# A change to a kernel

A Trainium2 kernel in raw Bass. Each change is traced through the code before it is run; then its result is given, and at the end why.

## The inputs

The reference program's inputs, by name, type and shape:

~~~text
x: float32 [8, 64, 512]
ctx_4096: float32 [8, 1601, 512]
L0_xattn_Wq_d: float32 [512, 64]
L0_xattn_W_qk: float32 [64, 512]
L0_xattn_Wkv_d: float32 [512, 32]
L0_xattn_Wv_u: float32 [32, 512]
L0_attn_freqs_cos: float32 [1, 64]
L0_attn_freqs_sin: float32 [1, 64]
L0_attn_wq: float32 [4096, 512]
L0_attn_wk: float32 [1024, 512]
L0_attn_wv: float32 [1024, 512]
L0_attn_wo: float32 [512, 4096]
L0_attn_k_cache: float32 [128, 32, 8, 128]
L0_attn_v_cache: float32 [128, 32, 8, 128]
L0_attn_block_idx: int32 [16]
L0_ffn_w1: float32 [1792, 512]
L0_ffn_mean_w1: float32 [1792, 512]
L0_ffn_w2: float32 [512, 1792]
L0_ffn_mean_w2: float32 [512, 1792]
L0_ffn_w3: float32 [1792, 512]
L0_ffn_mean_w3: float32 [1792, 512]
~~~

## The kernel

This version passes the check below. Parts that the changes do not touch are left out, as marked.

~~~python
from contextlib import ExitStack
import concourse.bass as bass
from concourse import mybir
F32 = mybir.dt.float32
F32R = mybir.dt.float32r
I32 = mybir.dt.int32
ALU = mybir.AluOpType
ACT = mybir.ActivationFunctionType
AX = mybir.AxisListType
P = 128
BANK = 512
BATCH, SEQ, DIM = 8, 64, 512
TOK = BATCH * SEQ
TT = TOK // P
DC = DIM // P
EPS = 1e-5
XH, LQ, LKV, XHD = 16, 64, 32, 32
NCTX = 1601
FULL = NCTX // P
TAIL = NCTX - FULL * P
KT = FULL + 1
XQ = XH * SEQ
QTILES = XQ // P
GROUPS = P // LKV
PER_GROUP = FULL // GROUPS
MAIN = PER_GROUP * P
SHIFT = 3 * LKV
# ... lines 28 to 30 left out
NH, NKV, HD = 32, 8, 128
REP = NH // NKV
BLOCK, NBLK, TOPK = 32, 128, 16
NSEL = TOPK * BLOCK
ST = NSEL // P
KEYS = NSEL + SEQ
HALF = KEYS // 2
GSCALE = float(HD) ** -0.5
INTER = 1792
CH = INTER // P
# ... lines 41 to 47 stand in the diff
    eng.wait_ge(sem, count)
def stand_alone(eng, core):
    eng.wait_ge(core.first_stage, 1)
class Core:
    def __init__(self, nc, ctx, arg, out):
        self.nc, self.ctx, self.arg, self.out = nc, ctx, arg, out
        self.address = {}
        self.psum = ctx.enter_context(nc.psum_tensor("psum", [P, 8, BANK], F32))
# ... lines 56 to 59 left out
        self.cache = self.sb("cache", [P, 2, ST, NKV * HD])
# ... lines 61 to 63 left out
    def sb(self, name, shape, dt=F32, ctx=None):
        self.address[name] = (self.nc.sbuf_base + 31) // 32 * 32
        return (ctx or self.ctx).enter_context(self.nc.sbuf_tensor(name, shape, dt))
    def over(self, name, shape, dt, old, skip=0):
        return self.nc.alloc_sbuf_tensor_at(name, shape, dt, offset=self.address[old] + skip)
    def sem(self, name, ctx=None):
        return (ctx or self.ctx).enter_context(self.nc.semaphore(name))
class LayerNorm:
    def __init__(self, core, name, ctx, parts=None, exact=None, exact_tokens=0, first_bank=0, normed=None, banks=None):
        self.core, self.parts, self.exact, self.exact_tokens, self.first_bank = core, parts, exact, exact_tokens, first_bank
# ... lines 74 to 90 left out
    def bank(self, j):
# ... lines 92 to 163 left out
    def tile_low(self, dve, j):
        dve.wait_ge(self.s_high, j + 1)
        cols = slice(j * P, (j + 1) * P)
# ... lines 167 to 187 left out
    def low_parts(self, dve):
        for j in range(TT):
            dve.wait_ge(self.s_tr, j + 1)
            dve.wait_ge(self.s_high, j + 1)
            cols = slice(j * P, (j + 1) * P)
# ... lines 193 to 195 left out
    ctx = core.arg["ctx"]
# ... lines 197 to 199 left out
    ctx = core.arg["ctx"]
    for c in range(DC):
        sp.dma_start(ctx_t[0][:, c, :], ctx[0:1, :, c, :].rearrange("a p n -> (a p) n")).then_inc(done[c], 16)
def gather_cache(core, sp, index):
    keys_by_feature = core.cache[:, 0].rearrange("p t c -> p (t c)")
    width = NKV * BLOCK
    for n in range(TOPK):
# ... lines 207 to 209 left out
        rows = slice((n * BLOCK) % P, (n * BLOCK) % P + BLOCK)
# ... lines 211 to 222 left out
def load_ffn_weights(core, raw, done, sp, c):
    for k, pair in enumerate((("w1", "mean_w1"), ("w3", "mean_w3"), ("w2", "mean_w2"))):
        for i, name in enumerate(pair):
            sp.dma_start(raw[:, k, i, :], core.arg[name][c * P:(c + 1) * P, :]).then_inc(done, 16)
PIECES = 4
PIECE_KEYS = 402
PIECE_AT = (0, 400, 800, NCTX - PIECE_KEYS)
# ... lines 230 to 245 stand in the diff
NORM1_BANK = (2, 3, 6, 7)
LATENT_BANK = (2, 3)
# ... lines 248 to 256 stand in the diff
def tiles_of(u):
    return range(2 * u, min(2 * u + 2, KT))
def cross_attention(core, w, own):
    nc, arg, psum = core.nc, core.arg, core.psum
    ctx_t = w["ctx_t"]
    index = core.sb("index", [1, TOPK], I32, ctx=own)
    c_parts = core.sb("c_parts", [P, C_WIDTH], ctx=own)
# ... lines 264 to 271 stand in the diff
    ones, c_nat, c_t, max_row, q_t, wv_u = (w[k] for k in ("ones", "c_nat", "c_t", "max_row", "q_t", "wv_u"))
    xn_t = core.over("xn_t", [P, DC, TOK], F32, "prob_sums0")
    normed = core.over("norm1_normed", [P, TT, DIM], F32, "prob_sums2")
    w_qk = core.over("w_qk", [2 * LQ, XH // 2, 2, LKV], F32, "prob_sums4")
# ... lines 276 to 308 left out
    s_kh = core.sem("first_keys_high_done", own)
    s_kl = core.sem("first_keys_low_done", own)
# ... lines 311 to 313 left out
    s_max = core.sem("max_part_done", own)
# ... lines 315 to 318 left out
    s_exp = core.sem("probs_done", own)
    s_add = core.sem("prob_pairs_summed", own)
    s_pv = core.sem("probs_used", own)
    s_den = core.sem("prob_sums_used", own)
# ... lines 323 to 325 left out
    s_rd = core.sem("den_inverted", own)
# ... lines 327 to 339 stand in the diff
        at, bank = 2 * LKV * odd, QUERY_BANK[j]
        return psum[at:at + rows, bank:bank + 2, :].rearrange("p k (h b n) -> p b (k h) n", b=2, n=SEQ)
    def query_rows(j, odd, first, last):
        return q_t[first:last, 2 * j:2 * j + 2, odd:XH:2, :]
    def key_pieces():
        bank = COMPRESS_BANK[0]
# ... lines 346 to 354 left out
    with nc.Block() as block:
        @block.sync
        def _(sp):
# ... lines 358 to 383 left out
            for b in range(2, BATCH):
                place_keys(b)
                if b + 2 < BATCH:
                    sp.wait_ge(s_c, b + 1)
                    load_context(core, ctx_t, sp, b + 2, b % 2)
            sp.wait_ge(s_idx, 16)
# ... lines 390 to 404 stand in the diff
                pool.wait_ge(s_chi, b + 1)
                wait(pool, s_ct, 16 * C_COPIES * (b - 1))
                pool.tensor_tensor(c_low[:, :], c_parts[:, :], c_high[:, :], ALU.subtract).then_inc(s_clo, 1)
# ... lines 408 to 440 left out
            for j in range(1, TT):
# ... lines 442 to 447 left out
                for odd in range(2):
                    pool.tensor_tensor(query_rows(j, odd, 2 * LKV, SHIFT), query_copy(j, odd),
                                       query_rows(j, odd, 0, LKV), ALU.subtract).then_inc(s_qlo[1], 1)
            pool.wait_ge(s_q, TT)
            pool.wait_ge(s_qlo[1], 2 * (TT - 1))
# ... lines 453 to 460 stand in the diff
                    compressed_low(b + 3)
        @block.tensor
        def _(pe):
            def compress(b, parts=range(DC + 1)):
                bank = COMPRESS_BANK[b]
                if parts[0] == 0:
                    if b == 1:
                        pe.wait_ge(s_cqsb, 2)
                    elif b == 2:
                        pe.wait_ge(s_max, MAXIMA * (b - 1) + 1)
                    elif b > 2:
                        pe.wait_ge(s_max, MAXIMA * (b - 1) - 1)
                    if b > 0:
                        pe.wait_ge(s_ctx[b % 2], 16 * (b // 2 + b % 2))
                for c in parts:
                    if b == 0 and c < DC:
                        pe.wait_ge(s_ctx0[c], 16)
                    for g in range(GROUPS if c < DC else 0):
                        pe.matmul(psum[g * LKV:(g + 1) * LKV, bank, 0:MAIN], w["wkv_d"][:, c, :],
                                  ctx_t[b % 2][:, c, g * MAIN:(g + 1) * MAIN], start=(c == 0), stop=(c == DC - 1))
                if parts[-1] == DC:
                    for c in range(DC):
                        for g in range(GROUPS):
                            mm = pe.matmul(psum[g * LKV:(g + 1) * LKV, bank, MAIN:C_WIDTH], w["wkv_d"][:, c, :],
                                           ctx_t[b % 2][:, c, FULL * P:NCTX], start=(c == 0), stop=(c == DC - 1))
                    mm.then_inc(s_c, 1)
            def natural(b):
                bank = NATURAL_BANK[b]
                pe.wait_ge(s_cp, b + 1)
                if b == 1:
                    pe.wait_ge(s_cnat, 1)
                for i in range(PER_GROUP):
                    pe.transpose(psum[:, bank, i * P:(i + 1) * P], c_parts[:, i * P:(i + 1) * P], core.ident[:, :])
                pe.transpose(psum[0:TAIL, bank, MAIN:MAIN + LKV], c_parts[0:LKV, MAIN:C_WIDTH],
# ... lines 495 to 503 stand in the diff
                if i == 0:
                    pe.wait_ge(s_qhi, 2 * (b // 2 + 1))
# ... lines 506 to 514 stand in the diff
                        pe.wait_ge(s_cnat, b + 2)
                elif i == 3 and b == 1:
                    pe.wait_ge(s_cnat, 3)
# ... lines 518 to 524 stand in the diff
                                   q_t[0:SHIFT, b, 2 * qt:2 * qt + 2, :].rearrange("p h n -> p (h n)"),
                                   c_t[0:SHIFT, b % 3, at:at + PIECE_KEYS], start=True, stop=True)
                mm.then_inc(s_sa, 1)
# ... lines 528 to 533 left out
            def scores(b, t):
                lhs = c_t[0:STACK, b % 3, t * P:t * P + rows_of(t)]
                rhs = q_t[0:STACK, b, :, :].rearrange("p h n -> p (h n)")
                for half in range(2):
                    n = HALVES * b + 2 * t + half
                    wait(pe, s_exp, n - SCORE_BANKS + 1)
                    if t == 0 and half == 0:
# ... lines 541 to 582 stand in the diff
                    pe.wait_ge(s_max, MAXIMA * (b + 2) + 1)
                elif b + 1 < BATCH:
                    pe.wait_ge(s_shift, BATCH)
                else:
                    pe.wait_ge(s_mix, b)
                pe.wait_ge(s_u, 2 * (b + 1))
                pe.wait_ge(s_d, 2 * (b + 1))
                for j in range(XH // 2):
                    for half in range(2):
                        mm = pe.matmul(psum[half * SEQ:(half + 1) * SEQ, MIX_BANK, j * OW:(j + 1) * OW],
                                       u_all[:, half, j * SEQ:(j + 1) * SEQ], wv_u[:, half * (XH // 2) + j, :],
                                       start=True, stop=True)
                mm.then_inc(s_o, 1)
# ... lines 596 to 604 left out
            def queries(j):
# ... lines 606 to 616 left out
                for h in range(0, XH // 2, 2):
                    for r in range(2):
                        rows = slice(r * LQ, (r + 1) * LQ)
# ... lines 620 to 627 left out
            for j in range(1, TT):
# ... lines 629 to 638 stand in the diff
                    natural(1)
# ... lines 640 to 645 left out
            scores(0, 0)
# ... lines 647 to 684 stand in the diff
            def exponential(b, t):
                rows = rows_of(t)
                for half in range(2):
# ... lines 688 to 695 stand in the diff
                act.wait_ge(s_c, b + 1)
                wait(act, s_nat, b)
                wait(act, s_clo, b - 1)
                act.activation(c_parts[:, :], psum[:, COMPRESS_BANK[b], 0:C_WIDTH], ACT.Copy).then_inc(s_cp, 1)
            def compressed_high(b):
                act.wait_ge(s_cp, b + 1)
                wait(act, s_ct, 16 * C_COPIES * (b - 1))
                if b == 1:
                    act.wait_ge(s_kl, GROUPS + 1)
# ... lines 705 to 716 left out
            def latent_copied(k):
                a, b = ((0, P), (P, TOK))[k]
                act.wait_ge(s_cq, k + 1)
                act.activation(cq_t[:, a:b], psum[:, LATENT_BANK[k], 0:b - a], ACT.Copy).then_inc(s_cqsb, 1)
# ... lines 721 to 731 left out
            def first_keys():
                act.wait_ge(s_c, 1)
                act.activation(c_high[:, :], psum[:, COMPRESS_BANK[0], 0:C_WIDTH], ACT.Copy).then_inc(s_chi, 1)
# ... lines 735 to 741 stand in the diff
            norm.tile_exact(act, 0)
            norm.rest_root(act)
            latent_copied(0)
            queries_high(0)
# ... lines 746 to 752 stand in the diff
            act.activation(warm[:, :], ones[:, 0:1], ACT.Exp)
# ... lines 754 to 759 left out
            for b in range(BATCH):
# ... lines 761 to 771 left out
                if b + 3 < BATCH:
                    compressed_high(b + 3)
            copy_den(BATCH - 1)
        @block.vector
# ... lines 776 to 782 stand in the diff
                dve.tensor_reduce(max_part[:, qt, pair:pair + 1], psum[:, bank:bank + 2, 0:PIECE_KEYS],
                                  AX.XY, ALU.max).then_inc(s_max, 1)
            def negate_max(b):
                dve.wait_ge(s_max, MAXIMA * (b + 1))
                wait(dve, s_mt, b)
                dve.tensor_reduce(max_row[:, :, SHIFT], max_part[:, :, :], AX.X, ALU.max,
                                  negate=True).then_inc(s_neg, 1)
# ... lines 790 to 802 stand in the diff
                                    psum[half * 2 * LKV:(half + 1) * 2 * LKV, U_BANK, :]).then_inc(s_u, 1)
            def update_x(b):
                rows = slice((b % 2) * SEQ, (b % 2 + 1) * SEQ)
# ... lines 806 to 809 left out
                wait(dve, s_x, b // 2)
                for half in range(2):
                    at = slice(half * SEQ, (half + 1) * SEQ)
# ... lines 813 to 838 left out
            for odd in range(2):
                dve.wait_ge(s_qhi, odd + 1)
                dve.tensor_tensor(query_rows(0, odd, 2 * LKV, SHIFT), query_bank(0, odd, LKV),
                                  query_rows(0, odd, 0, LKV), ALU.subtract).then_inc(s_qlo[0], 1)
            dve.wait_ge(s_chi, 1)
            for n, (rows, bank, cols, keys) in enumerate(key_pieces()):
                dve.wait_ge(s_kh, n + 1 if n < GROUPS - 1 else GROUPS + 1)
                dve.tensor_tensor(c_t[LKV:2 * LKV, 0, keys], psum[rows, bank, cols], c_high[rows, cols],
                                  ALU.subtract).then_inc(s_kl, 1)
            dve.wait_ge(s_kl, GROUPS + 1)
            dve.wait_ge(s_kh, GROUPS + 1)
# ... lines 850 to 856 stand in the diff
            dve.wait_ge(s_rest, 2)
            negate_max(0)
            rope_matrix()
            for b in range(BATCH):
                lead = b + 1 < BATCH
# ... lines 862 to 867 left out
                if lead:
                    negate_max(b + 1)
                else:
# ... lines 871 to 879 stand in the diff
def rotated_keys(core, own, norm, kv, qo, xe, k_high, k_low, v_new):
    nc, arg, psum = core.nc, core.arg, core.psum
    kv_t, s_w = kv["by_feature"], kv["in"]
    selected = core.cache[:, 0].rearrange("p t c -> p (t c)").rearrange("p (n g k) -> p n g k", n=TOPK, g=NKV)
# ... lines 884 to 979 left out
def head_bank(i):
    return 6 + i % 2
def turn_bank(qt):
    return 4 + qt % 2
def attention_and_ffn(core, own, qo, raw0, xh, xl, k_high, k_low, v_sel, v_new):
    nc, arg, psum = core.nc, core.arg, core.psum
# ... lines 986 to 990 left out
    probs = core.sb("head_probs", [P, TT, KEYS], ctx=own)
# ... lines 992 to 1006 left out
    def over(name, shape, dtype, old, skip=0):
        return nc.alloc_sbuf_tensor_at(name, shape, dtype, offset=core.address[old] + skip)
    rows = 4 * DIM
# ... lines 1010 to 1019 left out
    ones = core.sb("ones", [P, P], ctx=own)
# ... lines 1021 to 1028 stand in the diff
    s_raw = [core.sem(f"ffn_raw_in{i}", own) for i in range(SLOTS)]
    s_ones = core.sem("ones_ready", own)
    s_tot = core.sem("abs_summed", own)
    s_all = core.sem("abs_spread", own)
    s_co = core.sem("coeff_ready", own)
# ... lines 1034 to 1046 left out
    wnames = (("w1", "mean_w1"), ("w3", "mean_w3"), ("w2", "mean_w2"))
    flat = {n: arg[n].rearrange("r c -> (r c)").rearrange("(p f) -> p f", p=P) for pair in wnames for n in pair}
# ... lines 1049 to 1056 left out
    def run(eng, head):
# ... lines 1058 to 1062 left out
        for i in range(REP):
            head(NKV - 1, i, True, True, i < REP - 1)
    with nc.Block() as block:
# ... lines 1066 to 1080 stand in the diff
                    wait(sp, s["wol"], REP * (g - 1) + i + 1)
                    load_output_weight(core, qo, sp, g, i)
            for c in range(1, CH):
                if c < SLOTS:
                    sp.wait_ge(s["s"], TT * NH)
# ... lines 1086 to 1096 left out
        def _(pe):
# ... lines 1098 to 1103 left out
                    mm.then_inc(s["q"], 1)
            def score(g, n, qt):
# ... lines 1106 to 1111 stand in the diff
                    for step, (a, b) in enumerate(PASSES):
                        mm = pe.matmul(psum[:, bank, 0:HALF], q_t[a][:, qt * P:(qt + 1) * P],
                                       (k_high, k_low)[b][:, keys], start=(step == 0), stop=(step == 2))
                mm.then_inc(s["s"], 1)
            def turn_probs(g, i, qt):
                last = REP * g + i - 1
                bank = psum[:, turn_bank(qt), :]
                pe.wait_ge(s["norm"], TT * last + qt + 1)
# ... lines 1120 to 1132 left out
            def mix(i, last):
                bank = psum[:, head_bank(i), :]
                pe.wait_ge(s["taill"], last + 1)
                pe.wait_ge(s["th"], TT * (last + 1))
                for t in range(ST):
                    pe.matmul(bank, value[0][:, t, :], probs_t[0][:, t, :], start=(t == 0), stop=False)
                pe.matmul(bank, value[0][:, ST, :], probs_t[0][:, ST, :], start=False, stop=False)
                pe.wait_ge(s["vl"], 2 * ((last // REP) + 1) if isinstance(last, int) else vl_at[0])
                pe.matmul(bank, value[1][:, ST, :], probs_t[0][:, ST, :], start=False, stop=False)
                for t in range(ST):
                    pe.matmul(bank, value[1][:, t, :], probs_t[0][:, t, :], start=False, stop=False)
                pe.wait_ge(s["tl"], TT * (last + 1))
                for t in range(ST):
                    mm = pe.matmul(bank, value[0][:, t, :], probs_t[1][:, t, :],
                                   start=False, stop=(t == ST - 1))
                mm.then_inc(s["pv"], 1)
            def output(g, qt):
                bank = psum[:, turn_bank(qt), :]
# ... lines 1151 to 1162 left out
            def head(g, i, this, last, nxt):
                n = REP * g + i
                vl_at[0] = 2 * g + (2 if i else 0)
                for qt in range(TT):
# ... lines 1167 to 1171 left out
                    if last:
                        if qt == 0:
                            pe.wait_ge(s["ql"], n + 1)
# ... lines 1175 to 1179 left out
                if last:
                    mix(i, n - 1)
# ... lines 1182 to 1194 stand in the diff
                    pe.wait_ge(s["tl"], TT * (NH - 1) + qt - 1)
                else:
                    pe.wait_ge(s["exp"], TT * NH)
# ... lines 1198 to 1272 left out
        def _(act):
            flat_high = wq_t[0][:, :, :].rearrange("p c d -> p (c d)")
            def query_weight_high(g, i):
                act.wait_ge(wq_in[i], 16 * (g + 1))
                act.activation(flat_high, wq_nat[:, i, :], ACT.Copy).then_inc(s["wqh"], 1)
            def queries_high(i, n):
                act.wait_ge(s["q"], n + 1)
                act.activation(q_t[0][:, :], psum[:, head_bank(i), :], ACT.Copy).then_inc(s["qh"], 1)
            def head(g, i, this, last, nxt):
                n = REP * g + i
# ... lines 1283 to 1290 stand in the diff
                    act.wait_ge(s["tt"], n)
                    act.activation(probs_t[0][0:SEQ, ST, :], psum[0:SEQ, head_bank(i), :], ACT.Copy).then_inc(s["tailh"], 1)
# ... lines 1293 to 1298 left out
                    query_weight_high(g + (i + 2) // REP, (i + 2) % REP)
# ... lines 1300 to 1317 stand in the diff
                wait(act, s["pt"], TT * (n - 1) + qt + 1)
                act.activation(probs[:, qt, :].rearrange("p (a k) -> p a k", a=2),
                               psum[:, 2 * (qt % 2):2 * (qt % 2) + 2, 0:HALF],
# ... lines 1321 to 1391 left out
        def _(dve):
            def query_weight_low(g, i):
                dve.wait_ge(s["wqh"], REP * g + i + 1)
                dve.tensor_tensor(flat_wq(1), wq_nat[:, i, :], flat_wq(0), ALU.subtract).then_inc(s["wql"], 1)
            def queries_low(i, n):
                dve.wait_ge(s["qh"], n + 1)
                dve.tensor_tensor(q_t[1][:, :], psum[:, head_bank(i), :], q_t[0][:, :], ALU.subtract).then_inc(s["ql"], 1)
# ... lines 1399 to 1415 left out
            def invert(n, qt):
                dve.wait_ge(s["exp"], TT * n + qt + 1)
                wait(dve, s["norm"], TT * (n - 1) + qt + 1)
                dve.reciprocal(rden[:, qt:qt + 1], den[:, qt:qt + 1]).then_inc(s["rd"], 1)
            def output_weight_low(g, i):
                dve.wait_ge(s["woh"], REP * g + i + 1)
                dve.tensor_tensor(wo_t[1][:, i, :], wo_nat[:, i, :], wo_t[0][:, i, :],
                                  ALU.subtract).then_inc(s["wol"], 1)
            def head(g, i, this, last, nxt):
                n = REP * g + i
# ... lines 1426 to 1431 stand in the diff
                                          AX.XY, ALU.max, negate=True).then_inc(s["max"], 1)
# ... lines 1433 to 1456 left out
                    values_low(g)
# ... lines 1458 to 1467 stand in the diff
                                  ALU.subtract).then_inc(s["taill"], 1)
            def add_output(g, qt, bank):
                dve.wait_ge(s["o"], TT * (g - 1) + qt + 1)
                dve.tensor_tensor(core.x[:, qt, :], psum[:, bank, :],
                                  core.x[:, qt, :], ALU.add).then_inc(s["xo"], 1)
# ... lines 1473 to 1537 left out
        def _(pool):
            def values(g):
                pool.tensor_copy(value[0][:, 0:ST, :], v_sel[:, :, bass.ds(g * HD, HD)]).then_inc(s["vh"], 1)
                pool.tensor_copy(value[0][:, ST, :],
                                 v_new[:, bass.ds(g, 1), :].rearrange("p a d -> p (a d)")).then_inc(s["vh"], 1)
            def head(g, i, this, last, nxt):
# ... lines 1544 to 1546 left out
                for qt in range(TT):
# ... lines 1548 to 1570 stand in the diff
                    pool.wait_ge(norm.s_norm, TT)
                wait(pool, s_wl, 3 * (c - 1) if c > 2 else 0)
                pool.tensor_tensor(quant_of(c), raw[c % SLOTS][:, :, 0, :], raw[c % SLOTS][:, :, 1, :],
# ... lines 1574 to 1584 stand in the diff
def layer(nc, out, **arg):
    with ExitStack() as ctx:
        core = Core(nc, ctx, arg, out)
# ... lines 1588 to 1593 left out
                "ones": core.sb("ones_by_latent", [P, LKV], ctx=own),
                "c_nat": core.sb("c_nat", [P, 3, KT, LKV], ctx=own),
                "c_t": core.sb("c_t", [P, 3, KT * P], F32R, ctx=own),
# ... lines 1597 to 1671 left out
~~~

## The check

Each version is built for the chip and then run in the instruction-level simulator with its race detector on. The run must end, and the outputs must be finite and agree with the reference within bounds. A version can fail by a data race, a semaphore race, a deadlock, NaN or inf, wrong values, a read of memory that it has not written, or a refusal by the build. The simulator fills memory that was never written with NaN and refuses most reads of bytes that still belong to an earlier tile. The race detector takes semaphore waits and drains, with what follows from them, as order. Queue order serves between TensorE's matmuls and transposes, except in the row-tile case below; on another engine it does not order a compute instruction's write after an earlier compute instruction's read, whatever the distance. It also counts as data races, when nothing orders them, two engines on one PSUM bank and 32-partition quadrant, reads included; two matmuls from different row tiles of one tiling mode into one bank and quadrant; and two Pool instructions in which different Q7 cores both read or both write the same 16 partitions, the cores being counted from each operand's start partition. A wait on an engine's compute instruction covers its earlier compute instructions. Most reads of SBUF or PSUM bytes last written under another tensor's name are refused, padding included.

## Change 1, to the kernel above

~~~diff
--- before.py
+++ after.py
@@ -41,7 +41,7 @@
 SLOTS = 3
 PASSES = ((0, 0), (0, 1), (1, 0))
 WSIZE = INTER * DIM
-PIECE = WSIZE // P // (NH - REP)
+PIECE = WSIZE // P // (NKV - 1)
 def wait(eng, sem, count):
     if isinstance(count, int) and count <= 0:
         return
@@ -230,16 +230,26 @@
 PAIRS = PIECES // 2
 MAXIMA = PAIRS * QTILES
 UNITS = (KT + 1) // 2
-ADDS = KT // 2
+VISITS = (UNITS + 1) // 2
+RING, SUMS = 8, 6
 HALVES = 2 * KT
 SCORE_BANKS = 3
 U_BANK = 3
 C_COPIES = 3 * (GROUPS + 1)
 C_WIDTH = MAIN + TAIL
-SUM_OF = {1: 0, 2: 0, 3: 0, 5: 1, 6: 1, 7: 1, 9: 2, 10: 2, 11: 2, 12: 2}
-SUMMED = len(SUM_OF)
-def sums_after(t):
-    return sum(1 for i in SUM_OF if i <= t) + (t + 1 in SUM_OF and t not in SUM_OF)
+STEADY = ((0, 1, 2, 3), (4, 5, 6, 7), (8, 9, 10, 11, 12))
+FEWER = ((0, 1, 2), (3, 4, 5), (6, 7), (8, 9), (10, 11, 12))
+FEWEST = ((0, 1, 2), (3, 4), (5, 6), (7, 8), (9, 10), (11,), (12,))
+GROUPED = (STEADY,) * (BATCH - 3) + (FEWER, FEWER, FEWEST)
+def adds_of(b):
+    return [(t, n, t == tiles[1]) for n, tiles in enumerate(GROUPED[b]) for t in tiles[1:]]
+def adds_before(b):
+    return sum(len(adds_of(i)) for i in range(b))
+def adds_through(b, t):
+    done = [i + 1 for i, (at, n, first) in enumerate(adds_of(b)) if t == at or (first and t == GROUPED[b][n][0])]
+    return adds_before(b) + done[0] if done else 0
+def sum_number(b, n):
+    return sum(1 for i in range(b) for tiles in GROUPED[i] if len(tiles) > 1) + n
 COMPRESS_BANK = (4, 3, 6) + (4,) * (BATCH - 3)
 NATURAL_BANK = (2, 2, 7) + (5,) * (BATCH - 3)
 TURN_BANK, DEN_BANK, MIX_BANK = 6, 4, 6
@@ -248,9 +258,9 @@
 QUERY_BANK = (0, 0, 0, 2)
 QUERIES_AT = {8: 2, 11: 3}
 CONTEXT_AT = {2: (0,), 3: (1,), 4: (2,), 5: (3,), 6: (DC,)}
-def max_bank(i):
-    if i < 2:
-        return (6, 4)[i]
+def max_bank(b, i):
+    if b == 0 or i < 2:
+        return (6, 4)[i % 2]
     return (4, 6)[i % 2]
 def rows_of(t):
     return P if t < FULL else TAIL
@@ -264,8 +274,8 @@
     c_high = core.sb("c_high", [P, C_WIDTH], F32R, ctx=own)
     c_low = core.sb("c_low", [P, C_WIDTH], F32R, ctx=own)
     max_part = core.sb("max_part", [P, QTILES, PAIRS], ctx=own)
-    probs = [core.sb(f"probs{i}", [P, XQ], ctx=own) for i in range(4)]
-    sums = [core.sb(f"prob_sums{i}", [P, XQ], ctx=own) for i in range(ADDS)]
+    sums = [core.sb(f"prob_sums{i}", [P, XQ], ctx=own) for i in range(SUMS)]
+    probs = [core.sb(f"probs{i}", [P, XQ], ctx=own) for i in range(RING)]
     u_all = core.sb("u_all", [P, 2, BANK], ctx=own)
     rden = core.sb("rden", [P, XH // 2], ctx=own)
     mixed = core.sb("mixed", [P, XH, XHD], ctx=own)
@@ -327,13 +337,20 @@
     s_mix = core.sem("mix_scaled", own)
     s_x = core.sem("x_updated", own)
     def prob_buffer(b, t):
-        return probs[(KT * b + t) % 4]
-    def units_done(b, t):
-        g = KT * b + t - 4
-        return (g // KT) * UNITS + (g % KT) // 2 + 1 if g >= 0 else 0
-    def pairs_summed(b, t):
-        g = KT * b + t - 4
-        return (g // KT) * SUMMED + sums_after(g % KT) if g >= 0 else 0
+        return probs[(KT * b + t) % RING]
+    def tile_before(b, t):
+        return divmod(KT * b + t - RING, KT)
+    def visits_done(b, t):
+        a, n = tile_before(b, t)
+        return VISITS * a + n // 4 + 1 if a >= 0 else 0
+    def tile_summed(b, t):
+        a, n = tile_before(b, t)
+        return adds_through(a, n) if a >= 0 else 0
+    def sum_buffer(b, n):
+        return sums[sum_number(b, n) % SUMS]
+    def sum_freed(b, n):
+        old = sum_number(b, n) - SUMS
+        return sum(1 for i in range(BATCH) if sum_number(i, 0) <= old)
     def query_copy(j, odd):
         return sums[(2 * (j - 1) + odd) % 4][0:LKV, :].rearrange("p (b h n) -> p b h n", b=2, h=XH // 2)
     def query_bank(j, odd, rows):
@@ -390,15 +407,14 @@
             gather_cache(core, sp, index)
         @block.gpsimd
         def _(pool):
-            def add_tile(b, t):
+            def add_tile(b, t, n, first):
                 rows = slice(0, rows_of(t))
-                total = sums[3 * (b % 2) + SUM_OF[t]]
-                first = t - 1 not in SUM_OF
+                total = sum_buffer(b, n)
                 pool.wait_ge(s_exp, HALVES * b + 2 * t + 2)
                 if first:
-                    wait(pool, s_den, b - 1)
+                    wait(pool, s_den, sum_freed(b, n))
                 else:
-                    pool.wait_ge(s_add, SUMMED * b + sums_after(t) - 1)
+                    pool.wait_ge(s_add, adds_through(b, t) - 1)
                 pool.tensor_tensor(total[rows, :], (prob_buffer(b, t - 1) if first else total)[rows, :],
                                    prob_buffer(b, t)[rows, :], ALU.add).then_inc(s_add, 1)
             def compressed_low(b):
@@ -453,8 +469,8 @@
             pool.memset(c_t[SHIFT:STACK, 1:3, :].bitcast(F32), 1.0).then_inc(s_rest, 1)
             pool.wait_ge(s_rest, 5)
             for b in range(BATCH):
-                for t in SUM_OF:
-                    add_tile(b, t)
+                for t, n, first in adds_of(b):
+                    add_tile(b, t, n, first)
                     if b == 0 and t == 1:
                         compressed_low(2)
                 if b + 3 < BATCH:
@@ -495,9 +511,9 @@
                              core.ident[0:LKV, 0:LKV]).then_inc(s_nat, 1)
             def max_scores(b, i):
                 qt, pair = divmod(i, PAIRS)
-                bank = max_bank(i)
+                bank = max_bank(b, i)
                 if i == 0 and b == 0:
-                    pe.wait_ge(s_kl, GROUPS + 1)
+                    pe.wait_ge(s_kl, GROUPS - 1)
                     pe.wait_ge(s_kh, GROUPS + 2)
                 elif i == 0:
                     pe.wait_ge(s_ct, 16 * C_COPIES * b)
@@ -506,9 +522,10 @@
                     pe.wait_ge(s_qlo[b > 1], 2 * (b // 2 if b > 1 else 1))
                     wait(pe, s_shift, b)
                 elif i == 1 and b == 0:
+                    pe.wait_ge(s_kh, GROUPS + 3)
                     pe.wait_ge(s_cp, 1)
                 elif i == 1 and b == 1:
-                    pe.wait_ge(s_max, MAXIMA - 1)
+                    pe.wait_ge(s_max, MAXIMA)
                 elif i == 1:
                     pe.wait_ge(s_d, 2 * (b - 1))
                     if b + 1 < BATCH:
@@ -518,7 +535,7 @@
                 elif i == 3 and b > 1:
                     pe.wait_ge(s_mix, b - 1)
                 else:
-                    pe.wait_ge(s_max, MAXIMA * b + (2 if i == 2 else i - 1))
+                    pe.wait_ge(s_max, MAXIMA * b + (2 if i == 2 and b > 0 else i - 1))
                 for k in range(2):
                     at = PIECE_AT[2 * pair + k]
                     mm = pe.matmul(psum[:, bank + k, 0:PIECE_KEYS],
@@ -541,42 +558,46 @@
                         pe.wait_ge(s_shift, b + 1)
                     pe.matmul(psum[0:rows_of(t), n % SCORE_BANKS, :], lhs,
                               rhs[:, half * BANK:(half + 1) * BANK], start=True, stop=True).then_inc(s_sb, 1)
-            def values(b, u):
-                tiles = tiles_of(u)
-                pe.wait_ge(s_exp, HALVES * b + 2 * tiles[-1] + 2)
-                if u == 0:
+            def values(b, units):
+                pe.wait_ge(s_exp, HALVES * b + 2 * tiles_of(units[-1])[-1] + 2)
+                if units[0] == 0:
                     pe.wait_ge(s_cnat, b + 1)
                     wait(pe, s_u, 2 * b)
-                for half in range(2):
-                    cols = slice(half * BANK, (half + 1) * BANK)
-                    for odd, t in enumerate(tiles):
-                        at = 2 * LKV * half + LKV * odd
-                        mm = pe.matmul(psum[at:at + LKV, U_BANK, :], c_nat[:, b % 3, t, :],
-                                       prob_buffer(b, t)[:, cols], start=(u == 0), stop=(t + 2 >= KT))
+                for u in units:
+                    for half in range(2):
+                        cols = slice(half * BANK, (half + 1) * BANK)
+                        for odd, t in enumerate(tiles_of(u)):
+                            at = 2 * LKV * half + LKV * odd
+                            mm = pe.matmul(psum[at:at + LKV, U_BANK, :], c_nat[:, b % 3, t, :],
+                                           prob_buffer(b, t)[:, cols], start=(u == 0), stop=(t + 2 >= KT))
                 mm.then_inc(s_pv, 1)
-            def denominators(b):
+            def tail_and_denominators(b):
+                parts = GROUPED[b]
+                def add_up(n, odd, half):
+                    rows = slice(0, rows_of(parts[n][-1])) if len(parts[n]) == 1 else slice(0, P)
+                    part = prob_buffer(b, parts[n][0]) if len(parts[n]) == 1 else sum_buffer(b, n)
+                    at = 2 * LKV * half + LKV * odd
+                    return pe.matmul(psum[at:at + LKV, DEN_BANK, :], ones[rows, :],
+                                     part[rows, half * BANK:(half + 1) * BANK], start=(n < 2), stop=(n + 2 >= len(parts)))
                 if b + 3 < BATCH:
                     pe.wait_ge(s_cp, b + 4)
                 elif b + 1 < BATCH:
                     pe.wait_ge(s_max, MAXIMA * (b + 2) - 1)
                 else:
                     pe.wait_ge(s_d, 2 * b)
-                def add_up(half, odd, k, start, stop):
-                    at = 2 * LKV * half + LKV * odd
-                    return pe.matmul(psum[at:at + LKV, DEN_BANK, :], ones[:, :],
-                                     sums[3 * (b % 2) + k][:, half * BANK:(half + 1) * BANK], start=start, stop=stop)
                 pe.wait_ge(s_exp, HALVES * (b + 1))
-                pe.wait_ge(s_add, SUMMED * b + 3)
+                pe.wait_ge(s_add, adds_through(b, parts[0][-1]))
                 for half in range(2):
                     at = 2 * LKV * half
                     mm = pe.matmul(psum[at:at + LKV, U_BANK, :], c_nat[0:TAIL, b % 3, KT - 1, :],
                                    prob_buffer(b, KT - 1)[0:TAIL, half * BANK:(half + 1) * BANK], start=False, stop=True)
-                    add_up(half, 1, 0, True, False)
+                    add_up(0, 1, half)
                 mm.then_inc(s_pv, 1)
-                pe.wait_ge(s_add, SUMMED * (b + 1))
-                for half in range(2):
-                    add_up(half, 0, 1, True, True)
-                    mm = add_up(half, 1, 2, False, True)
+                for n in range(1, len(parts), 2):
+                    wait(pe, s_add, adds_through(b, parts[n + 1][-1]))
+                    for half in range(2):
+                        add_up(n, 0, half)
+                        mm = add_up(n + 1, 1, half)
                 mm.then_inc(s_den, 1)
             def mix(b):
                 if b + 2 < BATCH:
@@ -629,10 +650,11 @@
                 norm.tile_turn(pe, j)
             compress(0)
             latent_queries(1)
-            natural(0)
             queries(1)
             for i in range(MAXIMA):
                 max_scores(0, i)
+                if i == 1:
+                    natural(0)
                 if i in CONTEXT_AT:
                     compress(1, CONTEXT_AT[i])
                 if i == 7:
@@ -647,38 +669,48 @@
             scores(0, 1)
             for b in range(BATCH):
                 lead = b + 1 < BATCH
-                if lead:
-                    max_scores(b + 1, 0)
-                for u in range(UNITS - 2):
-                    scores(b, 2 * u + 2)
+                def maximum(i):
                     if lead:
-                        max_scores(b + 1, 3 * u + 1 if u == 0 else 3 * u)
-                    if b == 0 and u == 0:
-                        compress(2)
-                    scores(b, 2 * u + 3)
-                    if b > 0 and u == 0:
-                        mix(b - 1)
-                    if lead and u > 0:
-                        max_scores(b + 1, 3 * u + 1)
-                    values(b, u)
-                    if b == 0 and u == 0:
-                        natural(2)
-                    if lead:
-                        max_scores(b + 1, 3 * u + 2)
-                scores(b, KT - 1)
-                if lead:
-                    max_scores(b + 1, MAXIMA - 1)
-                values(b, UNITS - 2)
+                        max_scores(b + 1, i)
+                maximum(0)
+                scores(b, 2)
+                if b == 0:
+                    maximum(1)
+                    compress(2)
+                scores(b, 3)
+                if b > 0:
+                    maximum(1)
+                    mix(b - 1)
+                maximum(2)
+                if b == 0:
+                    natural(2)
+                scores(b, 4)
+                maximum(3)
+                scores(b, 5)
+                maximum(4)
+                values(b, range(0, 2))
+                for t in range(6, 10):
+                    maximum(t - 1)
+                    scores(b, t)
+                maximum(9)
+                values(b, range(2, 4))
+                for t in range(10, KT):
+                    maximum(t)
+                    scores(b, t)
+                maximum(KT)
+                values(b, range(4, 6))
+                maximum(KT + 1)
+                maximum(KT + 2)
                 if b + 3 < BATCH:
                     compress(b + 3)
                 if lead:
                     turn_max(b + 1)
-                denominators(b)
                 if b + 3 < BATCH:
                     natural(b + 3)
                 if lead:
                     scores(b + 1, 0)
                     scores(b + 1, 1)
+                tail_and_denominators(b)
             mix(BATCH - 1)
         @block.scalar
         def _(act):
@@ -688,8 +720,8 @@
                     n = HALVES * b + 2 * t + half
                     act.wait_ge(s_sb, n + 1)
                     if half == 0:
-                        wait(act, s_pv, units_done(b, t))
-                        wait(act, s_add, pairs_summed(b, t))
+                        wait(act, s_pv, visits_done(b, t))
+                        wait(act, s_add, tile_summed(b, t))
                     act.activation(prob_buffer(b, t)[0:rows, half * BANK:(half + 1) * BANK],
                                    psum[0:rows, n % SCORE_BANKS, :], ACT.Exp, scale=XSCALE).then_inc(s_exp, 1)
             def compressed(b):
@@ -735,7 +767,9 @@
                 for rows, bank, cols, keys in key_pieces():
                     act.activation(c_t[0:LKV, 0, keys], psum[rows, bank, cols], ACT.Copy).then_inc(s_kh, 1)
                 act.wait_ge(s_kh, GROUPS + 1)
-                act.activation(c_t[2 * LKV:SHIFT, 0, 0:NCTX], c_t[0:LKV, 0, 0:NCTX], ACT.Copy).then_inc(s_kh, 1)
+                latent_copied(1)
+                for cols in (slice(0, 2 * PIECE_AT[1] + 2), slice(2 * PIECE_AT[1] + 2, NCTX)):
+                    act.activation(c_t[2 * LKV:SHIFT, 0, cols], c_t[0:LKV, 0, cols], ACT.Copy).then_inc(s_kh, 1)
             act.dma_start(wq_d[:, :, :], arg["Wq_d"].rearrange("p (c q) -> p c q", c=DC)).then_inc(s_wq, 16)
             act.dma_start(w_qk_in[:, :, :], arg["W_qk"].rearrange("q (h l) -> q h l", l=LKV)).then_inc(s_wq, 16)
             norm.tile_root(act, 0)
@@ -746,7 +780,6 @@
             for j in range(1, TT):
                 norm.tile_exact(act, j)
             first_keys()
-            latent_copied(1)
             queries_high(1)
             queries_copied(1)
             act.wait_ge(s_rest, 1)
@@ -776,7 +809,7 @@
         def _(dve):
             def take_max(b, i):
                 qt, pair = divmod(i, PAIRS)
-                bank = max_bank(i)
+                bank = max_bank(b, i)
                 dve.wait_ge(s_sa, MAXIMA * b + i + 1)
                 if i == 0:
                     wait(dve, s_neg, b)
@@ -790,13 +823,13 @@
             def place_values(b):
                 bank = NATURAL_BANK[b]
                 dve.wait_ge(s_nat, b + 1)
-                wait(dve, s_pv, UNITS * (b - 2))
+                wait(dve, s_pv, VISITS * (b - 2))
                 dve.tensor_copy(c_nat[:, b % 3, 0:FULL, :].rearrange("p (g i) l -> p i g l", g=GROUPS),
                                 psum[:, bank, 0:MAIN].rearrange("p (i g l) -> p i g l", i=PER_GROUP, g=GROUPS))
                 dve.tensor_copy(c_nat[0:TAIL, b % 3, FULL, :],
                                 psum[0:TAIL, bank, MAIN:MAIN + LKV]).then_inc(s_cnat, 1)
             def copy_u(b):
-                dve.wait_ge(s_pv, UNITS * (b + 1))
+                dve.wait_ge(s_pv, VISITS * (b + 1))
                 wait(dve, s_o, b)
                 for half in range(2):
                     dve.tensor_copy(u_all[0:2 * LKV, half, :],
@@ -850,7 +883,7 @@
             dve.tensor_copy(c_parts[:, :], psum[:, COMPRESS_BANK[0], 0:C_WIDTH]).then_inc(s_cp, 1)
             for i in range(MAXIMA):
                 take_max(0, i)
-                if i == 0:
+                if i == 2:
                     place_values(0)
                 if i == 8:
                     place_values(1)
@@ -871,9 +904,9 @@
                     update_x(b - 1)
                 if b > 0:
                     add_mixed(b - 1)
-                copy_u(b)
                 if b + 3 < BATCH:
                     place_values(b + 3)
+                copy_u(b)
             update_x(BATCH - 1)
             add_mixed(BATCH - 1)
             dve.wait_ge(s_x, BATCH // 2)
@@ -1021,8 +1054,9 @@
     warm = core.sb("table_warm", [P, 1], ctx=own)
     total = core.sb("abs_total", [P, 3], ctx=own)
     part = core.sb("abs_part", [P, 3], ctx=own)
-    slot = core.sb("w_piece", [P, 3, 2, PIECE], ctx=own)
-    s_piece = core.sem("w_piece_in", own)
+    pieces = [over(f"w_piece{k}", [P, 2, PIECE], F32, "cache", 8 * k * PIECE) for k in range(2)]
+    pieces.append(core.sb("w_piece2", [P, 2, PIECE], ctx=own))
+    s_piece = [core.sem(f"w_piece_in{k}", own) for k in range(3)]
     s_pdiff = core.sem("w_piece_diff_done", own)
     s_abs = core.sem("w_piece_abs_done", own)
     coeff = core.sb("coeff", [P, 3], ctx=own)
@@ -1066,15 +1100,15 @@
         @block.sync
         def _(sp):
             load_ffn_weights(core, raw[0], s_raw[0], sp, 0)
-            def load_piece(h):
-                for k in range(3):
-                    for j, n in enumerate(wnames[k]):
-                        sp.dma_start(slot[:, k, j, :], flat[n][:, bass.ds(h * PIECE, PIECE)]).then_inc(s_piece, 16)
             with sp.Fori(1, NKV) as g:
                 for i in range(REP):
-                    sp.wait_ge(s_abs, 3 * (REP * (g - 1) + i) + 1)
-                    load_piece(REP * (g - 1) + i)
-                    stand_alone(sp, core)
+                    if i == 1:
+                        sp.wait_ge(s_abs, 3 * (g - 1) + 1)
+                        for k in range(3):
+                            for j, n in enumerate(wnames[k]):
+                                sp.dma_start(pieces[k][:, j, :], flat[n][:, bass.ds((g - 1) * PIECE, PIECE)]
+                                             ).then_inc(s_piece[k], 16)
+                        stand_alone(sp, core)
                     wait(sp, s["wql"], REP * (g - 1) + i + 1)
                     load_query_weight(core, qo, sp, g, i)
                     stand_alone(sp, core)
@@ -1106,6 +1140,11 @@
                 wait(pe, s["exp"], TT * n + qt - 1)
                 if qt == 0:
                     pe.wait_ge(s["ql"], n + 1)
+                if isinstance(g, int) and n == NH - 2 and qt == 1:
+                    pe.wait_ge(s_tot, NKV)
+                    pe.matmul(psum[:, 3, HALF:HALF + 3], ones[:, :], total[:, :], start=True, stop=True).then_inc(s_all, 1)
+                elif isinstance(g, int) and n == NH - 2 and qt == 3:
+                    pe.wait_ge(s_co, 1)
                 for half in range(2):
                     bank = 2 * (qt % 2) + half
                     keys = bass.ds(g * KEYS + half * HALF, HALF)
@@ -1182,13 +1221,6 @@
                 if i == 0 and last:
                     for qt in range(TT):
                         output(g, qt)
-                        if qt == 2 and isinstance(g, int):
-                            pe.wait_ge(s_tot, NH - REP)
-                            pe.wait_ge(s["ql"], n + 2)
-                            pe.matmul(psum[:, head_bank(i + 1), 0:3], ones[:, :], total[:, :], start=True,
-                                      stop=True).then_inc(s_all, 1)
-                    if isinstance(g, int):
-                        pe.wait_ge(s_co, 1)
             def turn_last(qt):
                 pe.wait_ge(s["norm"], TT * (NH - 1) + qt + 1)
                 if qt < 2:
@@ -1283,8 +1315,6 @@
                 for qt in range(TT - 1):
                     if last:
                         turned_high(g, i, qt)
-                    if qt == 0:
-                        abs_sum(g, i, 0)
                     if this:
                         exponential(n, qt)
                 if last:
@@ -1300,18 +1330,19 @@
                 if this and i > 0:
                     output_weight_high(g, i)
                 early_weights(g, i)
-                for k in range(1, 3):
-                    abs_sum(g, i, k)
                 if last:
                     act.wait_ge(s["pv"], n)
                     act.activation(mixed_t[0][:, (i - 1) % REP, :], psum[:, head_bank(i), :], ACT.Copy).then_inc(s["ah"], 1)
                 if this and i == 0:
                     output_weight_high(g, i)
-            def abs_sum(g, i, k):
-                if isinstance(g, int) and (g == 0 and i == 0 or g == NKV - 1 and i > 0):
-                    return
-                act.wait_ge(s_pdiff, 3 * (REP * g + i - 1) + k + 1)
-                act.activation(slot[:, k, 0, :], slot[:, k, 0, :], ACT.Abs,
+                if last and i == 0:
+                    for k in range(3):
+                        abs_sum(g, k)
+            def abs_sum(g, k):
+                if k == 0:
+                    act.wait_ge(s_tot, g)
+                act.wait_ge(s_pdiff, 3 * (g - 1) + k + 1)
+                act.activation(pieces[k][:, 0, :], pieces[k][:, 0, :], ACT.Abs,
                                accum_out=part[:, k:k + 1]).then_inc(s_abs, 1)
             def exponential(n, qt):
                 act.wait_ge(s["max"], TT * n + qt + 1)
@@ -1426,6 +1457,10 @@
                 for qt in range(TT):
                     if this:
                         dve.wait_ge(s["s"], TT * n + qt + 1)
+                        if isinstance(g, int) and n == NH - 2 and qt == 1:
+                            dve.wait_ge(s_all, 1)
+                            dve.tensor_scalar(coeff[:, :], psum[:, 3, HALF:HALF + 3], 1.0 / WSIZE, None,
+                                              ALU.mult).then_inc(s_co, 1)
                         wait(dve, s["exp"], TT * (n - 1) + qt + 1)
                         dve.tensor_reduce(neg_max[:, qt:qt + 1],
                                           psum[:, 2 * (qt % 2):2 * (qt % 2) + 2, 0:HALF],
@@ -1458,10 +1493,6 @@
                 if i == 0 and last:
                     for qt in range(1, TT):
                         add_output(g, qt, turn_bank(qt))
-                        if qt == 2 and isinstance(g, int):
-                            dve.wait_ge(s_all, 1)
-                            dve.tensor_scalar(coeff[:, :], psum[:, head_bank(i + 1), 0:3], 1.0 / WSIZE, None,
-                                              ALU.mult).then_inc(s_co, 1)
             def tail_low(i, n):
                 dve.wait_ge(s["tailh"], n)
                 dve.tensor_tensor(probs_t[0][SEQ:P, ST, :], psum[0:SEQ, head_bank(i), :], probs_t[0][0:SEQ, ST, :],
@@ -1548,23 +1579,18 @@
                     pool.wait_ge(s["rd"], TT * n + qt + 1)
                     pool.tensor_tensor(probs[:, qt, :], probs[:, qt, :], rden[:, qt:qt + 1].to_broadcast([P, KEYS]),
                                        ALU.mult).then_inc(s["norm"], 1)
+                if i == 1 and last and not (isinstance(g, int) and g == 0):
+                    pool.wait_ge(s_abs, 3 * g + 1)
+                    pool.tensor_tensor(total[:, :], total[:, :], part[:, :], ALU.add).then_inc(s_tot, 1)
                 if i == 0:
                     wait(pool, s["pv"], n)
                     values(g)
-                piece(g, i)
-                if isinstance(g, int) and (g, i) == (NKV - 1, 0):
-                    difference(0)
-            def piece(g, i):
-                n = REP * g + i
-                if not (isinstance(g, int) and (g == 0 and i == 0 or g == NKV - 1 and i > 0)):
-                    pool.wait_ge(s_abs, 3 * n + 1)
-                    pool.tensor_tensor(total[:, :], total[:, :], part[:, :], ALU.add).then_inc(s_tot, 1)
-                if isinstance(g, int) and g == NKV - 1:
-                    return
-                pool.wait_ge(s_piece, 96 * (n + 1))
-                for k in range(3):
-                    pool.tensor_tensor(slot[:, k, 0, :], slot[:, k, 0, :], slot[:, k, 1, :],
-                                       ALU.subtract).then_inc(s_pdiff, 1)
+                if i == 0 and last:
+                    pool.wait_ge(s["vl"], 2 * g + 2)
+                    for k in range(3):
+                        pool.wait_ge(s_piece[k], 32 * g)
+                        pool.tensor_tensor(pieces[k][:, 0, :], pieces[k][:, 0, :], pieces[k][:, 1, :],
+                                           ALU.subtract).then_inc(s_pdiff, 1)
             def difference(c):
                 pool.wait_ge(s_raw[c % SLOTS], 96 * (c // SLOTS + 1))
                 if c == 2:
@@ -1574,11 +1600,15 @@
                                    ALU.subtract).then_inc(s_diff, 1)
             pool.memset(ones[:, :], 1.0).then_inc(s_ones, 1)
             pool.wait_ge(s_ones, 1)
-            pool.memset(total[:, :], 0.0).then_inc(s_abs, 1)
+            pool.memset(part[:, :], 0.0).then_inc(s_abs, 1)
             pool.wait_ge(s_abs, 1)
+            pool.memset(total[:, :], 0.0).then_inc(s_tot, 1)
+            pool.wait_ge(s_tot, 1)
             pool.memset(value[1][SEQ:P, ST, :].bitcast(F32), 0.0).then_inc(s["vz"], 1)
             pool.wait_ge(s["vz"], 1)
             pool.wait_ge(core.cache_in, 2 * TOPK * 16)
+            pool.wait_ge(s["wql"], 2)
+            difference(0)
             run(pool, head)
             for c in range(1, CH):
                 difference(c)
~~~

### Trace

1. Hunks in order.
- `PIECE` goes from 256 to 7168/7 = 1024.
- `VISITS` = 4, `RING` = 8, `SUMS` = 6, and `GROUPED` with its counting helpers.
- `max_bank(b, i)`: batch 0 alternates 6, 4.
- `probs` grows from 4 to 8 buffers, allocated after `sums`.
- Ring helpers for `s_pv`, `s_add`, `s_den`; `add_tile` and its loop.
- `max_scores` waits on `s_kl`, `s_kh`, `s_max`.
- `values` takes two units; `tail_and_denominators` writes banks 3 and 4.
- `natural(0)` moves behind `max_scores(0, 1)`; the PE batch loop is reordered.
- `exponential` waits; `first_keys` splits a copy and takes in `latent_copied(1)`.
- DVE: `VISITS` counts, `place_values(0)` at i = 2, `place_values` before `copy_u`.
- `pieces` over `cache`, three `s_piece`, one load per group.
- The coefficient matmul and its DVE read move to bank 3.
- `abs_sum` and Pool sums once per group, new memsets, `difference(0)` moved early.

2. Probability ring. `s_pv` rises four times a batch: tiles 0-3, 4-7, 8-11, tail. `n // 4 + 1` gives 1, 2, 3, 4. Tile (0,8) reuses (0,0) and needs visit 1, issued after `scores(b, 5)`. Tile (0,12) needs visit 2, issued after `scores(b, 9)`. Tile (b+1,0) reuses (b,5), visit 2, so the late tail does not block it. Tile (b+1,7) reuses (b,12); the tail is issued after `scores(b + 1, 1)`. `tile_summed` covers Pool's reads, including a group's first tile through the `first and` clause. The ring neither cycles nor overwrites early.

3. Sum slots. `sum_number(i, 0)` = 0, 3, 6, 9, 12, 15, 20, 25. Batch 2, n = 0: old = 0, `s_den` ≥ 1. Batch 5, n = 3: number 18, old 12 belongs to batch 4, `s_den` ≥ 5. Batch 7, n = 1: old 20 belongs to batch 6, `s_den` ≥ 7, issued after `scores(7, 1)`. Each wait names the right owner. Batches 0 and 1 keep slots 0-2 and 3-5.

4. Denominators. For seven parts, odd = 1 takes n = 0, 2, 4, 6 and odd = 0 takes 1, 3, 5. `start` falls on n = 0, 1, in different quadrants of bank 4; `stop` falls on 5, 6. Singles (11,) and (12,) occur only in batch 7 and are read after `s_exp` ≥ 208. Tile 12 uses rows 0:65 on both operands, from partition 0, so unwritten rows stay unread. Bank 4 is freed by `s_cp` ≥ b+4, `s_max`, or `s_d` ≥ 2b.

5. First keys. `max_scores(0, 0)` reads keys 0:402 and 400:802. `s_kh` ≥ 6 is the copy of columns 0:802. `s_kl` ≥ 3 covers 3 × 384 = 1152 keys if `key_pieces` yields groups in order; its body is left out. For i = 1, `s_kh` ≥ 7 covers the rest, and `s_cp` ≥ 1 follows DVE's `wait_ge(s_kl, GROUPS + 1)`. With banks 6, 4, 6, 4, the wait `s_max` ≥ i−1 frees the bank of i−2. i = 15 sits on 4-5, matched by `s_max` ≥ `MAXIMA` for (1,1).

6. Moved `natural(0)`. Its wait `s_cp` ≥ 1 formerly stood before `queries(1)`, which writes banks 0-1. DVE reads `query_bank(0, odd, LKV)` there, signalling `s_qlo[0]`. Does `queries(1)` wait for that read itself? The deciding lines 606-616 are left out. `natural(0)` still waits on `s_cp` for bank 2, and `natural(1)` on `s_cnat` ≥ 1.

7. PE loop. The maxima run 0-4, 5-8, 9, 10-12, 13-15: all sixteen, in order. `natural(b + 3)` writes bank 5 after `compress(b + 3)` waited for `s_max` ≥ 16(b+2)−1, which is i = 14 on banks 4-5. `place_values(b + 3)` waits for `s_pv` ≥ 4(b+1), the tail's read of the same `c_nat` slot. For outer b = 1 to 5, `maximum(1)` waits on `s_d` and `s_cnat` before banks 4-5. The places of `copy_den`, the `s_shift` producer and `place_values(2)` are left out, so a cycle through them cannot be traced.

8. Pieces. `cache[:, 0]` is 4 × 1024 × 4 = 16384 bytes; two pieces of 8192 at skips 0 and 8192 fill exactly that, and `cache[:, 1]` is untouched. DMAs write them under the new names before any read. The printed reader `selected` lies in the earlier `rotated_keys`. Seven loads at (g−1)·1024 cover 7168 columns.

9. Piece counts. `s_abs` = 1 after the memset, then +3 per group. SP at g = 1 waits for 1, at g = 2 for 4, at g = 7 for 19: the previous group's Abs, which followed `s_pdiff`. The Trainium skill, "DMA: Bandwidth & Descriptors", warns that DMAs in flight on one semaphore can meet a partial count. Pool waits for the full 32g on each `s_piece[k]`, and the next pair issues only after `s_abs`, so the count is unambiguous. ACT's `s_tot` ≥ g orders its write of `part` after Pool's previous add. Pool's `s_abs` ≥ 3g+1 orders its add after the Abs and, through that chain, after its own earlier add. `s_tot` ends at 1 + 7 = `NKV`. `vl` ≥ 2g+2 matches the count `mix` uses for group g.

10. Coefficient in bank 3. At n = 30, qt = 1, PE has waited for `exp` ≥ 120, the last reader of banks 2-3; that exp itself followed DVE's `max`. The matmul writes columns 288:291; the scores then write 0:288 with `start`. The Trainium skill, "PSUM — Partial Sum Buffer", states that the first matmul clears written-bits, not data, so the three values remain readable. DVE reads them after `s["s"]` and `s_all`, with PE finished on that bank. ACT's exp waits for the later `max`, and qt = 3 waits for `s_co`. `s_tot` ≥ 8 comes from Pool's head (7,1), which needs only exps of n = 29. The three engines stay apart on bank 3.

11. Remaining places. `difference(0)` waits on `s_raw[0]` ≥ 96 and `wql` ≥ 2; the address of `quant_of(0)` and the consumers of `coeff` are left out. SBUF grows by 16 KiB in the cross-attention and 2 KiB later; the total cannot be formed.

12. Weighing. Every printed count agrees on first, middle and last trips, and no fault follows from printed lines. The riskiest new access that can be traced is the bank 3 coefficient, closed by `dve.wait_ge(s["s"], TT * n + qt + 1)` and `pe.wait_ge(s_co, 1)`. Open possibilities, none certain: a race on banks 0-1 (step 6), a cycle through unseen ACT or DVE order (step 7), space (step 11). The forecast is a pass, with moderate confidence.

Verdict before the run: it passes the check (chance of passing: 57 in 100).

### Result

The version passed the check. It also gave the right result on a Trainium2 chip.

## Why change 1 passed

A near version deadlocked:

~~~text
DeadlockException: Deadlock detected!
simulate(): machine quiescent with 17 timeline(s) still parked — deadlock:
  Core 0: DVE waits for ACT, ACT waits for PL, PL waits for DVE.
  The program has branches, so an instruction said to be still to come may never run.
  Core 0: DVE is stuck at I-7299 (TensorTensor, kernel.py:1444): turned_high_done (Sem209) is 16 and must be >= 17. ACT I-6422 (Activation, kernel.py:1355) adds 1 on each pass of its loop, and ACT is stuck in that loop at I-8281; 35 more instructions would add to it.
  Core 0: ACT is stuck at I-8281 (FusedRegOps, just before kernel.py:1345): 
~~~

From that version to this one:

~~~diff
--- before.py
+++ after.py
@@ -239,5 +239,5 @@
 C_WIDTH = MAIN + TAIL
 STEADY = ((0, 1, 2, 3), (4, 5, 6, 7), (8, 9, 10, 11, 12))
-FEWER = ((0, 1, 2), (3, 4, 5), (6, 7, 8), (9, 10), (11, 12))
+FEWER = ((0, 1, 2), (3, 4, 5), (6, 7), (8, 9), (10, 11, 12))
 FEWEST = ((0, 1, 2), (3, 4), (5, 6), (7, 8), (9, 10), (11,), (12,))
 GROUPED = (STEADY,) * (BATCH - 3) + (FEWER, FEWER, FEWEST)
@@ -1142,5 +1142,5 @@
                     pe.wait_ge(s["ql"], n + 1)
                 if isinstance(g, int) and n == NH - 2 and qt == 1:
-                    pe.wait_ge(s_tot, NKV - 1)
+                    pe.wait_ge(s_tot, NKV)
                     pe.matmul(psum[:, 3, HALF:HALF + 3], ones[:, :], total[:, :], start=True, stop=True).then_inc(s_all, 1)
                 elif isinstance(g, int) and n == NH - 2 and qt == 3:
@@ -1601,6 +1601,8 @@
             pool.memset(ones[:, :], 1.0).then_inc(s_ones, 1)
             pool.wait_ge(s_ones, 1)
-            pool.memset(total[:, :], 0.0).then_inc(s_abs, 1)
+            pool.memset(part[:, :], 0.0).then_inc(s_abs, 1)
             pool.wait_ge(s_abs, 1)
+            pool.memset(total[:, :], 0.0).then_inc(s_tot, 1)
+            pool.wait_ge(s_tot, 1)
             pool.memset(value[1][SEQ:P, ST, :].bitcast(F32), 0.0).then_inc(s["vz"], 1)
             pool.wait_ge(s["vz"], 1)
~~~

The weakest place is the new hand-over of `part` between ACT and Pool. The rule comes from the code: the first trip of a wait needs an increment made before the loop where the add that it counts comes later in the same trip, behind that wait.

`abs_sum` opens with `act.wait_ge(s_tot, g)` at the end of head (g, 0). Pool's add for group g stands in head (g, 1), behind `pool.wait_ge(s_abs, 3 * g + 1)`. At g = 1 no add has run, so the count of 1 must come from `pool.memset(total[:, :], 0.0).then_inc(s_tot, 1)`. With seven adds the total is 8, hence `pe.wait_ge(s_tot, NKV)`. The `part` memset keeps `s_abs` at 1 for SP's first wait.

In the near version the `total` memset raised `s_abs`, so `s_tot` stayed 0. The first add needed `s_abs` ≥ 4, from Abs instructions that stand behind ACT's wait.

The message fits. `turned_high_done` is 16 = 4 × `TT` and DVE needs 17, likely from ACT's `turned_high` in head (1, 1), while ACT is parked at I-8281 before reaching it. The message is cut before ACT's semaphore, but line 1345 is the Abs of `abs_sum`, and the first wait before it is `act.wait_ge(s_tot, g)`, which a count of 0 cannot meet. Pool's wait on DVE is likely `s["rd"]` in head (1, 1). The near version on a chip: not run.

The trace in hindsight. Step 9 decided it: it tied ACT's `s_tot` ≥ g to Pool's adds and counted 1 + 7 = `NKV`. It did not run g = 1, where the memset alone meets the wait.

Step 10 leaves out one wait where it says that Pool's head (7,1) "needs only exps of n = 29". Its add also waits for `s_abs` ≥ 22, the Abs instructions of ACT's head (7,0). Those stand before the exps of n = 29 in ACT's order, so the step's conclusion holds and no cycle follows.

Steps 5, 6, 7 and 11 rested on left-out lines. The pass settles, for the check, the race on banks 0-1, the cycle through unseen ACT or DVE order, and the space. The chip run gave the right result.

To carry over. When a change adds a wait of the form `sem >= g` on a consumer's add that comes later in the same trip, run the first trip by hand and name the increment that meets it. Then recount every final wait on that semaphore with the initial increment included.
